# A change to a kernel

A Trainium2 kernel in raw Bass. Each change is traced through the code before it is run; then its result is given, and at the end why.

## The inputs

From the reference program:

~~~python
kernel_name = 'mk_early_fusion_d1_tok_img768_r4_d3c0bb'
~~~

The reference program's inputs, by name, type and shape:

~~~text
x: float32 [16, 3, 224, 224]
txt: float32 [16, 128, 192]
L0_tok_W: float32 [192, 768]
L0_tok_b: float32 [192]
L0_tok_class_token: float32 [192]
L0_tok_pos_emb: float32 [197, 192]
L0_attn_sc_token: float32 [1, 196, 192]
L0_attn_W_qkv: float32 [192, 576]
L0_attn_W_proj: float32 [192, 192]
L0_attn_b_proj: float32 [192]
L0_ffn_gate_w: float32 [8, 192]
L0_ffn_w1: float32 [8, 192, 768]
L0_ffn_b1: float32 [8, 768]
L0_ffn_w2: float32 [8, 768, 192]
L0_ffn_b2: float32 [8, 192]
~~~

## The kernel

This version passes the check below. Parts that the changes do not touch are left out, as marked.

~~~python
import concourse.bass as bass
from concourse import mybir
from contextlib import ExitStack
import numpy as np
F32 = mybir.dt.float32
F32R = mybir.dt.float32r
I32 = mybir.dt.int32
U32 = mybir.dt.uint32
ALU = mybir.AluOpType
ACT = mybir.ActivationFunctionType
AX = mybir.AxisListType
B, CH, IMG, P = 16, 3, 224, 16
G = IMG // P
D, H, DH = 192, 12, 16
TXT = 128
SC = 196
NPATCH = G * G
N = NPATCH + 1 + TXT
NP = N + 1
ROWS = [NPATCH // 2, NPATCH // 2 + 1, TXT]
FIRST = [0, ROWS[0], ROWS[0] + ROWS[1]]
NT = 3
SCR = SC // 2
KD = D // 2
HG = 4
NG = H // HG
KC5 = NT + 2
PX = 8
E, HID, TOPK = 8, 768, 2
T = B * N
BLK = 256
NBLK = (T * TOPK + E * (BLK - 1)) // BLK
REG = T + BLK
XROWS = E * REG + BLK
ROW = D + 1
SCALE = float(DH) ** -0.5
LN_EPS = 1e-5
SKIP = 1 << 20
KMAX, KEXP = 126, 128
UNITS = [s for s in range(30) if s % 5 != 4][:18]
def has(b):
    return not isinstance(b, int) or 0 <= b < B
def wait(eng, sem, value):
    if isinstance(value, int) and value <= 0:
        return
    eng.wait_ge(sem, value)
def hold(eng):
    eng.nop(nofuse=True)
def wait_nearest(eng, candidates):
    for b, sem, value in candidates:
        if has(b):
            wait(eng, sem, value)
            return
def run_steps(eng, step):
    for i in (-2, -1, 0):
        step(i, i % 2)
    with eng.Fori(1, B - 4, 2) as i:
        step(i, 1)
        step(i + 1, 0)
    for i in range(B - 3, B + 1):
        step(i, i % 2)
def build(nc, x, txt, tok_w, tok_b, cls, pos, sc_tok, w_qkv, w_proj, b_proj, gate_w, w1, b1, w2, b2, out, stop=None):
    eq_d = nc.dram_tensor("eq_d", [2, 2, 2, H, DH, NP], F32, kind="Internal").ap()
    em_d = nc.dram_tensor("em_d", [2, 2, H, NP], F32, kind="Internal").ap()
    ec_d = nc.dram_tensor("ec_d", [2, H, DH, SC], F32, kind="Internal").ap()
    xs_d = nc.dram_tensor("xs_d", [XROWS, ROW], F32, kind="Internal").ap()
    ys_d = nc.dram_tensor("ys_d", [TOPK * T, D], F32, kind="Internal").ap()
    keep = ExitStack()
    sb = lambda st, name, shape, dt=F32: st.enter_context(nc.sbuf_tensor(name, shape, dt))
    pb = lambda st, name, shape: st.enter_context(nc.psum_tensor(name, shape, F32))
    sem = lambda st, name: st.enter_context(nc.semaphore(name))
    with keep:
        hs = sb(keep, "hs", [128, B, NT, D])
        gw = sb(keep, "gw", [128, B, NT, TOPK])
        ident = sb(keep, "ident", [128, 128])
        base = sb(keep, "base", [128, NT + 1, E])
        attend = ExitStack()
        with attend:
# ... lines 79 to 86 left out
            halfneg = sb(attend, "halfneg", [128, NT])
            ids = sb(attend, "ids", [128, NT, TOPK])
            qs = [sb(attend, f"qs{p}", [KEXP, H, NP], F32R) for p in range(2)]
            ko = [sb(attend, f"ko{p}", [KEXP, H, NP], F32R) for p in range(2)]
# ... lines 91 to 94 left out
            img = sb(attend, "img", [KD, G, IMG])
            setup(nc, sb, pb, sem, locals())
            attention(nc, sb, pb, sem, locals())
        if stop == "attend":
            dump(nc, sem, hs, out)
            return
        routed = ExitStack()
        with routed:
            table = sb(routed, "table", [1, 2, NBLK], I32)
            routing(nc, sb, pb, sem, locals())
            experts(nc, sb, pb, sem, locals())
            combine(nc, sb, pb, sem, locals())
def dump(nc, sem, hs, out):
    with ExitStack() as st:
        done = sem(st, "dbg_done")
        block = st.enter_context(nc.Block())
        @block.sync
        def _(sp):
            store_rows(sp, out, hs, done)
            sp.wait_ge(done, 16 * 4 * B)
def store_rows(sp, out, hs, done):
    for b in range(B):
        sp.dma_start(out[b, 1:1 + ROWS[0], :], hs[0:ROWS[0], b, 0, :]).then_inc(done, 16)
        sp.dma_start(out[b, 1 + ROWS[0]:1 + NPATCH, :], hs[0:ROWS[0], b, 1, :]).then_inc(done, 16)
        sp.dma_start(out[b, 0:1, :], hs[ROWS[0]:ROWS[1], b, 1, :]).then_inc(done, 16)
        sp.dma_start(out[b, NPATCH + 1:N, :], hs[0:TXT, b, 2, :]).then_inc(done, 16)
def setup(nc, sb, pb, sem, t):
    hs, ident, base = t["hs"], t["ident"], t["base"]
# ... lines 123 to 125 left out
    with ExitStack() as st:
# ... lines 127 to 132 left out
        kcs = sb(st, "kcs", [KD, 2, 2, SC], F32R)
        ps = [pb(st, f"su{i}", [128, 512]) for i in range(4)]
        w_in, s_in, q_in, c_in, p_in, b_in, h_in = (sem(st, f"su_{n}") for n in
                                                    ("w_in", "s_in", "q_in", "c_in", "p_in", "b_in", "h_in"))
        zeroed, made, turned, copied = (sem(st, f"su_{n}") for n in ("zeroed", "made", "turned", "copied"))
        summed, hi_done, ec_out, kc_in, cls_in, w_perm = (sem(st, f"su_{n}") for n in
                                                          ("summed", "hi_done", "ec_out", "kc_in", "cls_in", "w_perm"))
        block = st.enter_context(nc.Block())
        JOBS = PX + 1 + 2 + 2 + 2
        @block.sync
        def _(sp):
            sp.dma_start(wraw[:, :, :], t["tok_w"].rearrange("(h e) d -> e h d", h=2)).then_inc(w_in, 16)
            sp.dma_start(graw[:, :], t["gate_w"]).then_inc(s_in, 16)
            sp.dma_start(sraw[:, :, :], t["sc_tok"][0].rearrange("(a p) d -> p a d", a=2)).then_inc(s_in, 16)
            sp.dma_start(wqkv[:, :, :], t["w_qkv"].rearrange("(c p) n -> p c n", c=2)).then_inc(q_in, 16)
            pos = t["pos"]
            sp.dma_start(posb[0:ROWS[0], :, :],
                         pos[1:1 + NPATCH, :].rearrange("(a p) d -> p a d", a=2)).then_inc(p_in, 16)
            sp.dma_start(posb[ROWS[0]:ROWS[1], 1:2, :], pos[0:1, :].unsqueeze(1)).then_inc(p_in, 16)
            tb = t["tok_b"].unsqueeze(0)
            sp.dma_start(bias[0:ROWS[0], 0, :], tb.broadcast_to([ROWS[0], D])).then_inc(p_in, 16)
            sp.dma_start(bias[0:ROWS[0], 1, :], tb.broadcast_to([ROWS[0], D])).then_inc(p_in, 16)
            sp.dma_start(bias[ROWS[0]:ROWS[1], 1, :], t["cls"].unsqueeze(0)).then_inc(p_in, 16)
            sp.dma_start(hs[:, :, 2, :], t["txt"].rearrange("b t d -> t b d")).then_inc(h_in, 16)
            sp.dma_start(wpj[0:KD, :, :], t["w_proj"].rearrange("(c p) n -> p c n", c=2)).then_inc(b_in, 16)
            sp.dma_start(wpj[KD:KD + 1, 1, :], t["b_proj"].unsqueeze(0)).then_inc(b_in, 16)
            sp.wait_ge(summed, 2)
            sp.dma_start(hs[ROWS[0]:ROWS[1], :, 1, :],
                         posb[ROWS[0]:ROWS[1], 1:2, :].broadcast_to([1, B, D])).then_inc(cls_in, 16)
            sp.wait_ge(summed, 4)
            for hl in range(2):
                sp.dma_start(ec_d[hl].rearrange("(c h) d n -> (h d) c n", c=2),
                             kcs[:, hl, :, :].bitcast(F32)).then_inc(ec_out, 16)
            sp.wait_ge(ec_out, 32)
            sp.wait_ge(zeroed, 10)
            for s, hl in enumerate((0, 1, 0)):
                sp.dma_start(kc[DH * s:DH * s + DH, :, :].bitcast(F32),
                             ec_d[hl].rearrange("h d n -> d h n")).then_inc(kc_in, 16)
            sp.wait_ge(kc_in, 48)
            sp.wait_ge(cls_in, 16)
            sp.wait_ge(b_in, 32)
            sp.wait_ge(h_in, 16)
        @block.gpsimd
        def _(pool):
            pool.memset(ident[:, :], 0.0).then_inc(zeroed, 1)
            pool.memset(ut[:, :], 0.0).then_inc(zeroed, 1)
            pool.wait_ge(zeroed, 2)
            pool.affine_select(out=ident[:, :], in_=ident[:, :], compare_op=ALU.not_equal, fill=1.0, base=0,
                               pattern=[[-1, 128]], channel_multiplier=1).then_inc(made, 1)
            pool.affine_select(out=ut[:, :], in_=ut[:, :], compare_op=ALU.is_ge, fill=1.0, base=0,
                               pattern=[[-1, 128]], channel_multiplier=1).then_inc(made, 1)
            pool.iota(iota8[:, :], pattern=[[1, E]], base=0, channel_multiplier=0,
                      allow_small_or_imprecise_dtypes=True).then_inc(made, 1)
            pool.iota(base[:, 0, :], pattern=[[REG, E]], base=0, channel_multiplier=0,
                      allow_small_or_imprecise_dtypes=True).then_inc(made, 1)
            for tile in range(NT):
                pool.iota(ids[:, tile, :], pattern=[[T, TOPK]], base=FIRST[tile], channel_multiplier=1,
                          allow_small_or_imprecise_dtypes=True).then_inc(made, 1)
            pool.memset(halfneg[:, :], -0.5).then_inc(made, 1)
            for p in range(2):
                pool.memset(qs[p][:, :, :].bitcast(F32), 0.0).then_inc(zeroed, 1)
                pool.memset(ko[p][:, :, :].bitcast(F32), 0.0).then_inc(zeroed, 1)
                pool.memset(va[p][:, :, :, :], 0.0).then_inc(zeroed, 1)
            pool.memset(kc[:, :, :].bitcast(F32), 0.0).then_inc(zeroed, 1)
            pool.memset(vc[:, :, :, :], 0.0).then_inc(zeroed, 1)
            pool.wait_ge(zeroed, 10)
            for n, one in enumerate((ko[0][64:KEXP, :, :].bitcast(F32), ko[1][64:KEXP, :, :].bitcast(F32),
                                     kc[64:KEXP, :, :].bitcast(F32), va[0][:, :, :, DH:DH + 1],
                                     va[1][:, :, :, DH:DH + 1], vc[:, :, :, DH:DH + 1])):
                pool.wait_ge(made, 8 + n)
                pool.memset(one, 1.0).then_inc(made, 1)
            pool.wait_ge(made, 14)
        @block.tensor
        def _(pe):
            pe.wait_ge(made, 1)
            pe.wait_ge(w_perm, 2)
            job = 0
            for i in range(PX):
                if job >= 4:
                    pe.wait_ge(copied, job - 3)
                for eh in range(2):
                    last = pe.transpose(ps[job % 4][0:KD, eh * KD:(eh + 1) * KD],
                                        wperm[:, eh, i, :, :].rearrange("e j c -> e (j c)"), ident[0:KD, 0:KD])
                last.then_inc(turned, 1)
                job += 1
            pe.wait_ge(s_in, 32)
            pe.wait_ge(copied, job - 3)
            for c in range(2):
                last = pe.transpose(ps[job % 4][0:KD, c * E:(c + 1) * E], graw[:, c * KD:(c + 1) * KD], ident[0:E, 0:E])
            last.then_inc(turned, 1)
            job += 1
            for c in range(2):
                pe.wait_ge(copied, job - 3)
                for a in range(2):
                    last = pe.transpose(ps[job % 4][0:KD, a * SCR:(a + 1) * SCR], sraw[:, a, c * KD:(c + 1) * KD],
                                        ident[0:SCR, 0:SCR])
                last.then_inc(turned, 1)
                job += 1
            pe.wait_ge(q_in, 16)
            pe.wait_ge(copied, job)
            for c in range(2):
                for kd in range(2):
                    last = pe.matmul(ps[job % 4][0:KD, 0:SC], wqkv[:, kd, D + c * KD:D + (c + 1) * KD], sct[:, kd, :],
                                     start=kd == 0, stop=kd == 1)
                last.then_inc(turned, 1)
                job += 1
            for a in range(2):
                for kd in range(2):
                    last = pe.matmul(ps[job % 4][0:SCR, 0:D], sct[:, kd, a * SCR:(a + 1) * SCR], wqkv[:, kd, 2 * D:3 * D],
                                     start=kd == 0, stop=kd == 1)
                last.then_inc(turned, 1)
                job += 1
            assert job == JOBS
        @block.scalar
        def _(act):
            job = 0
            for i in range(PX):
                act.wait_ge(turned, job + 1)
                act.activation(wp[:, i, :], ps[job % 4][0:KD, 0:D], ACT.Copy).then_inc(copied, 1)
                job += 1
            act.wait_ge(turned, job + 1)
            act.activation(gt[:, :, :], ps[job % 4][0:KD, 0:2 * E].rearrange("p (c e) -> p c e", c=2),
                           ACT.Copy).then_inc(copied, 1)
            job += 1
            for c in range(2):
                act.wait_ge(turned, job + 1)
                act.activation(sct[:, c, :], ps[job % 4][0:KD, 0:SC], ACT.Copy).then_inc(copied, 1)
                job += 1
            for c in range(2):
                act.wait_ge(turned, job + 1)
                act.activation(kcs[:, 0, c, :], ps[job % 4][0:KD, 0:SC], ACT.Copy).then_inc(hi_done, 1)
                job += 1
            act.wait_ge(zeroed, 10)
            act.wait_ge(made, 14)
            for a in range(2):
                act.wait_ge(turned, job + 1)
                act.activation(vc[:, a, :, 0:DH], ps[job % 4][0:SCR, 0:D].rearrange("p (h d) -> p h d", h=H),
                               ACT.Copy).then_inc(copied, 1)
                job += 1
            act.wait_ge(copied, JOBS - 2)
        @block.vector
        def _(dve):
            for p in range(2):
                dve.memset(xt[p][:, :, N:NP], 0.0)
            dve.wait_ge(w_in, 16)
            for eh in range(2):
                dve.tensor_copy(wperm[:, eh, :, :, :],
                                wraw[:, eh, :].rearrange("e (c j i) -> e i j c", j=2, i=PX)).then_inc(w_perm, 1)
            dve.wait_ge(p_in, 16 * 5)
            dve.tensor_tensor(posb[0:ROWS[0], 0, :], posb[0:ROWS[0], 0, :], bias[0:ROWS[0], 0, :],
                              ALU.add).then_inc(summed, 1)
            dve.tensor_tensor(posb[:, 1, :], posb[:, 1, :], bias[:, 1, :], ALU.add).then_inc(summed, 1)
            for c in range(2):
                dve.wait_ge(hi_done, c + 1)
                dve.tensor_tensor(kcs[:, 1, c, :], ps[(PX + 3 + c) % 4][0:KD, 0:SC], kcs[:, 0, c, :].bitcast(F32),
                                  ALU.subtract).then_inc(summed, 1)
            dve.wait_ge(summed, 4)
def attention(nc, sb, pb, sem, t):
# ... lines 291 to 294 left out
    with ExitStack() as st:
# ... lines 296 to 300 left out
        on = sb(st, "on", [128, NT, D])
# ... lines 302 to 305 left out
        mr = sb(st, "mr", [2 * H, NP], F32R)
        xa = sb(st, "xa", [128, NT, TOPK, ROW])
        x2t = sb(st, "x2t", [KD, 2, N])
        st1 = sb(st, "st1", [128, NT, 6])
# ... lines 310 to 315 left out
        topi = sb(st, "topi", [128, NT, E], U32)
        topf = sb(st, "topf", [128, NT, TOPK])
        msk = sb(st, "msk", [128, NT, TOPK, E])
        both = sb(st, "both", [128, NT, E])
        ex = sb(st, "ex", [128, NT, E])
        zsum = sb(st, "zsum", [128, NT])
        den = sb(st, "den", [128, NT])
        place = sb(st, "place", [128, NT, E])
        pick = sb(st, "pick", [128, NT, TOPK, E])
        slotf = sb(st, "slotf", [128, NT, TOPK])
        slot = sb(st, "slot", [128, NT, TOPK], I32)
        ps_s = [pb(st, f"ps_s{i}", [128, 2, 512]) for i in range(2)]
        ps_m = [pb(st, f"ps_m{i}", [128, 512]) for i in range(2)]
        ps_o = pb(st, "ps_o", [128, 512])
        ps_j = pb(st, "ps_j", [128, 512])
        S = {}
        for n in """img_in patch_done patch_used ln1_stat ln1_mv ln1_eps ln1_rstd xh_done xt_done xt_copied
                    qk_done qk_hi qk_split eq_out q_in k_in v_done v_copied
                    mx_filled mx_read mx_comb m_split mt_done mt_copied em_out m_in
# ... lines 335 to 338 left out
                    sent cleared""".split():
            S[n] = sem(st, n)
        g_in = [[sem(st, f"{n}_in{g}") for g in range(NG)] for n in "qk"]
        block = st.enter_context(nc.Block())
        @block.sync
        def _(sp):
            def load_image(b):
                for h in range(2):
                    for c in range(CH):
                        src = x[b, c].rearrange("(g y) w -> y g w", y=P)
                        r = h * CH * P + c * P
                        sp.dma_start(img[r:r + P, :, 0:IMG - PX * h], src[:, :, PX * h:IMG]).then_inc(S["img_in"], 16)
            def expand(b, par, g):
                hh = slice(HG * g, HG * g + HG)
                for qk, dst, order in ((0, qs[par], (0, 0, 1)), (1, ko[par], (0, 1, 0))):
                    for s, hl in enumerate(order):
                        sp.dma_start(dst[DH * s:DH * s + DH, hh, :].bitcast(F32),
                                     eq_d[par, qk, hl, hh].rearrange("h d n -> d h n")).then_inc(g_in[qk][g], 16)
# ... lines 357 to 395 left out
        def _(pool):
            def rstd(b, mv, rs, mv_done, eps_done, rstd_done):
                wait(pool, mv_done, 3 * b + 3)
                hold(pool)
                pool.tensor_scalar(rs[:, :], mv[:, :, 1], LN_EPS, None, ALU.add).then_inc(eps_done, 1)
                wait(pool, eps_done, b + 1)
                hold(pool)
                pool.tensor_tensor(rs[:, :], rs[:, :], halfneg[:, :], ALU.pow).then_inc(rstd_done, 1)
            def step(i, par):
                if has(i + 2):
                    rstd(i + 2, mv1, rs1, S["ln1_mv"], S["ln1_eps"], S["ln1_rstd"])
                if has(i - 1):
                    rstd(i - 1, mv2, rs2, S["ln2_mv"], S["ln2_eps"], S["ln2_rstd"])
                    for tile in range(NT):
                        wait(pool, S["xa_done"], 3 * (i - 1) + tile + 1)
                        hold(pool)
                        r = ROWS[tile]
                        pool.tensor_copy(xa[0:r, tile, 1, 0:D], xa[0:r, tile, 0, 0:D]).then_inc(S["xa_copied"], 1)
                    pool.tensor_copy(xa[:, :, :, D:ROW].bitcast(I32), ids[:, :, :].unsqueeze(3)).then_inc(S["xa_copied"], 1)
                    pool.tensor_scalar(ids[:, :, :], ids[:, :, :], float(N), None, ALU.add).then_inc(S["ids_next"], 1)
                    wait(pool, S["slot_done"], i)
                    wait(pool, S["xa_copied"], 4 * i)
                    hold(pool)
                    for tile in range(NT):
                        for k in range(TOPK):
                            r = ROWS[tile]
                            pool.indirect_dma_start(
                                xs_d, bass.IndirectOffsetOnAxis(ap=slot[0:r, tile, k:k + 1], axis=0),
                                xa[0:r, tile, k, :], None).then_inc(S["sent"], 16)
            run_steps(pool, step)
            pool.wait_ge(S["sent"], 16 * 6 * B)
        @block.scalar
        def _(act):
            def step(i, par):
                for s in range(30):
# ... lines 431 to 445 left out
                    if s in (10, 11) and has(i + 2):
                        c = s - 10
                        wait(act, S["xt_done"], 2 * (i + 2) + c + 1)
                        act.activation(xt[par][:, c, 0:N], ps_j[0:KD, 0:N], ACT.Copy).then_inc(S["xt_copied"], 1)
                    if s in (6, 7) and has(i - 1):
                        c = s - 6
# ... lines 452 to 478 left out
        def _(pe):
            def patches(i, tile, lo, hi_):
                for p in range(lo, hi_):
                    last = pe.matmul(ps_j[0:ROWS[0], tile * D:(tile + 1) * D],
                                     img[:, 7 * tile:7 * tile + 7, :].rearrange("k g (w q) -> k q (g w)", q=P)[:, p],
                                     wp[:, p, :], start=p == 0, stop=p == PX - 1)
                return last
            def turn(i, src, c, done):
                for tile in range(NT):
                    r = ROWS[tile]
                    last = pe.transpose(ps_j[0:KD, FIRST[tile]:FIRST[tile] + r], src(tile, r, c), ident[0:r, 0:r])
                last.then_inc(done, 1)
            def turn_outputs(b, g):
                pe.wait_ge(S["ot_copied"], 3 * b + g + 1)
                for tile in range(NT):
                    last = pe.transpose(ps_j[:, 128 * tile:128 * tile + 128], ots[:, FIRST[tile]:FIRST[tile] + 128],
                                        ident[:, :])
                last.then_inc(S["ot_turned"], 1)
            def values(i, tiles, par):
                for tile in tiles:
                    r = ROWS[tile]
                    for kd in range(2):
                        last = pe.matmul(ps_j[0:r, (tile % 2) * D:(tile % 2 + 1) * D],
                                         xt[1 - par][:, kd, FIRST[tile]:FIRST[tile] + r], wqkv[:, kd, 2 * D:3 * D],
                                         start=kd == 0, stop=kd == 1)
                last.then_inc(S["v_done"], 1)
# ... lines 505 to 518 left out
            def maxima(i, par, unit, fills):
# ... lines 520 to 525 left out
                for f in fills:
                    n = 3 * unit + f
                    bank = ps_m[n % 2]
                    wait(pe, S["mx_read"], 54 * b + n - 1)
                    for e in ((f,) if f < 2 else (0, 1)):
                        h = HG * g + 2 * pr + e
                        q = qs[1 - par][0:KMAX, h, FIRST[tile]:FIRST[tile] + r]
                        if f < 2:
                            last = pe.matmul(bank[0:r, 0:NP], q, ko[1 - par][0:KMAX, h, :], start=True, stop=True)
                        else:
                            last = pe.matmul(bank[0:r, e * SC:(e + 1) * SC], q, kc[0:KMAX, h, :], start=True, stop=True)
                    last.then_inc(S["mx_filled"], 1)
            def step(i, par):
                for s in range(30):
# ... lines 540 to 585 left out
                    if s in (10, 11) and has(i + 2):
# ... lines 587 to 590 left out
                        else:
                            pe.wait_ge(S["xt_copied"], 2 * (i + 2) + 1)
                        turn(i, lambda tile, r, c: xh[0:r, tile, c * KD:(c + 1) * KD], c, S["xt_done"])
                    if s in (13, 14) and has(i - 1):
                        c = s - 13
                        if c == 0:
                            pe.wait_ge(S["xa_done"], 3 * i)
                            wait_nearest(pe, [(i + 2, S["xt_copied"], 2 * (i + 2) + 2), (i - 1, S["h2_done"], 3 * i)])
                        else:
                            pe.wait_ge(S["x2t_copied"], 2 * (i - 1) + 1)
                        turn(i, lambda tile, r, c: xa[0:r, tile, 0, c * KD:(c + 1) * KD], c, S["x2t_done"])
                    if s == 15 and has(i):
                        wait_nearest(pe, [(i - 1, S["x2t_copied"], 2 * i), (i + 2, S["xt_copied"], 2 * (i + 2) + 2)])
                        turn_outputs(i, 0)
                    if s == 16 and has(i - 1):
# ... lines 606 to 614 left out
                    if s in (17, 18, 19, 21) and has(i + 2):
                        j = (17, 18, 19, 21).index(s)
                        if j == 0:
                            pe.wait_ge(S["xt_copied"], 2 * (i + 2) + 2)
                            wait_nearest(pe, [(i - 1, S["topi_done"], 3 * i), (i, S["on_done"], 3 * i + 1)])
                        elif j == 3:
# ... lines 621 to 664 left out
        def _(dve):
# ... lines 666 to 702 left out
            def step(i, par):
                for s in range(30):
# ... lines 705 to 720 left out
                        for tile in (0, 1) if s == 8 else (2,):
                            r = ROWS[tile]
                            dve.tensor_tensor(hs[0:r, b, tile, :], ps_j[0:r, (tile % 2) * D:(tile % 2 + 1) * D],
                                              hs[0:r, b, tile, :], ALU.add).then_inc(S["h2_done"], 1)
                        if s == 9:
                            wait(dve, S["h2_done"], 3 * b + 3)
                            wait(dve, S["ln2_rstd"], b)
                            stats(b, hs, st2, mv2, S["ln2_stat"], S["ln2_mv"])
                    if s == 8 and has(i + 2):
                        b = i + 2
                        wait(dve, S["ln1_rstd"], b + 1)
                        wait(dve, S["xt_done"], 2 * b)
                        for tile in range(NT):
                            r = ROWS[tile]
                            dve.tensor_scalar(xh[0:r, tile, :], hs[0:r, b, tile, :], mv1[0:r, tile, 0:1],
                                              rs1[0:r, tile:tile + 1], ALU.subtract, ALU.mult).then_inc(S["xh_done"], 1)
                    if s == 11 and has(i - 1):
                        b = i - 1
                        wait(dve, S["ln2_rstd"], b + 1)
                        wait(dve, S["sent"], 96 * b)
                        wait(dve, S["x2t_done"], 2 * b)
                        for tile in range(NT):
                            r = ROWS[tile]
                            dve.tensor_scalar(xa[0:r, tile, 0, 0:D], hs[0:r, b, tile, :], mv2[0:r, tile, 0:1],
                                              rs2[0:r, tile:tile + 1], ALU.subtract, ALU.mult).then_inc(S["xa_done"], 1)
                    if s == 15 and has(i):
                        norm_outputs(i, 0)
                    if s == 16 and has(i - 1):
                        b = i - 1
                        wait(dve, S["logit_done"], b + 1)
                        hold(dve)
                        for tile in range(NT):
                            r = ROWS[tile]
                            dve.max(top[0:r, tile, :], ps_j[0:r, tile * E:(tile + 1) * E]).then_inc(S["top_done"], 1)
                        for tile in range(NT):
                            r = ROWS[tile]
                            wait(dve, S["top_done"], 3 * b + tile + 1)
                            hold(dve)
                            dve.max_index(topi[0:r, tile, :], top[0:r, tile, :], ps_j[0:r, tile * E:(tile + 1) * E])\
                                .then_inc(S["topi_done"], 1)
                        wait(dve, S["topi_done"], 3 * b + 3)
                        dve.tensor_copy(topf[:, :, :], topi[:, :, 0:TOPK]).then_inc(S["topf_done"], 1)
                        wait(dve, S["topf_done"], b + 1)
                        full = [128, NT, TOPK, E]
                        dve.tensor_tensor(msk[:, :, :, :], iota8[:, :].unsqueeze(1).unsqueeze(1).broadcast_to(full),
                                          topf[:, :, :].unsqueeze(3).broadcast_to(full), ALU.is_equal)\
                            .then_inc(S["msk_done"], 1)
                        wait(dve, S["msk_done"], b + 1)
                        dve.tensor_tensor(both[:, :, :], msk[:, :, 0, :], msk[:, :, 1, :], ALU.add)\
                            .then_inc(S["both_done"], 1)
                    if s in (17, 18, 19, 21) and has(i + 2):
                        j = (17, 18, 19, 21).index(s)
                        wait(dve, S["qk_hi"], 4 * (i + 2) + j + 1)
                        dve.tensor_tensor(qp[:, j // 2, 1, j % 2, :], ps_j[0:KD, 0:NP],
                                          qp[:, j // 2, 0, j % 2, :].bitcast(F32), ALU.subtract)\
                            .then_inc(S["qk_split"], 1)
                    if s == 20 and has(i - 1):
                        b = i - 1
                        wait(dve, S["prefix_done"], b + 1)
                        for tile in range(NT):
                            wait(dve, S["base_step"], 4 * b + tile)
                            dve.tensor_tensor(base[:, tile + 1, :], ps_j[:, (NT + tile) * E:(NT + tile + 1) * E],
                                              base[:, tile, :], ALU.add).then_inc(S["base_step"], 1)
                        wait(dve, S["base_step"], 4 * b + NT)
                        dve.tensor_tensor(place[:, :, :], ps_j[:, 0:NT * E].rearrange("p (t e) -> p t e", t=NT),
                                          base[:, 0:NT, :], ALU.add).then_inc(S["place_done"], 1)
                        wait(dve, S["place_done"], b + 1)
                        dve.tensor_copy(base[:, 0, :], base[:, NT, :]).then_inc(S["base_step"], 1)
                        dve.tensor_tensor(pick[:, :, :, :], msk[:, :, :, :],
                                          place[:, :, :].unsqueeze(2).broadcast_to([128, NT, TOPK, E]), ALU.mult)\
                            .then_inc(S["pick_done"], 1)
                        wait(dve, S["pick_done"], b + 1)
                        dve.tensor_reduce(slotf[:, :, :], pick[:, :, :, :], AX.X, ALU.add).then_inc(S["slotf_done"], 1)
                        wait(dve, S["slotf_done"], b + 1)
                        wait(dve, S["sent"], 96 * b)
                        dve.tensor_copy(slot[:, :, :], slotf[:, :, :]).then_inc(S["slot_done"], 1)
                        dve.tensor_tensor(ex[:, :, :], top[:, :, :], top[:, :, 0:1].broadcast_to([128, NT, E]),
                                          ALU.subtract).then_inc(S["ex_sub"], 1)
                    if s == 22 and has(i + 1):
                        b = i + 1
                        wait(dve, S["mx_read"], 54 * b + 54)
                        wait(dve, S["mt_done"], b)
                        dve.tensor_reduce(negm[:, :, :].rearrange("p t h -> p (t h)"), mxp[:, :, :], AX.X, ALU.max,
                                          negate=True).then_inc(S["mx_comb"], 1)
                        wait(dve, S["mx_comb"], b + 1)
                        dve.tensor_copy(negm2[:, :, 0, :].bitcast(F32R), negm[:, :, :]).then_inc(S["m_split"], 1)
                        wait(dve, S["m_split"], 2 * b + 1)
                        dve.tensor_tensor(negm2[:, :, 1, :].bitcast(F32R), negm[:, :, :], negm2[:, :, 0, :],
                                          ALU.subtract).then_inc(S["m_split"], 1)
                    if s == 23 and has(i + 1):
                        b = i + 1
                        wait(dve, S["mt_done"], b + 1)
                        wait(dve, S["em_out"], 16 * b)
                        dve.tensor_copy(mr[:, 0:N], ps_j[0:2 * H, 0:N]).then_inc(S["mt_copied"], 1)
                    if s == 23 and has(i - 1):
                        b = i - 1
                        wait(dve, S["ex_done"], b + 1)
                        dve.tensor_reduce(zsum[:, :], ex[:, :, :], AX.X, ALU.add).then_inc(S["z_done"], 1)
                        wait(dve, S["z_done"], b + 1)
                        dve.scalar_tensor_tensor(out=den[:, :], in0=zsum[:, :], scalar=1e-9, in1=ex[:, :, 1],
                                                 op0=ALU.mult, op1=ALU.add).then_inc(S["den_a"], 1)
                        wait(dve, S["den_a"], b + 1)
                        dve.tensor_tensor(den[:, :], den[:, :], ex[:, :, 0], ALU.add).then_inc(S["den_done"], 1)
                        wait(dve, S["den_done"], b + 1)
                        dve.reciprocal(den[:, :], den[:, :]).then_inc(S["rden_done"], 1)
                        wait(dve, S["rden_done"], b + 1)
                        dve.tensor_tensor(gw[:, b, :, :], ex[:, :, 0:TOPK],
                                          den[:, :].unsqueeze(2).broadcast_to([128, NT, TOPK]), ALU.mult)\
                            .then_inc(S["gw_done"], 1)
                    if s == 25 and has(i):
                        norm_outputs(i, 1)
                    if s in UNITS and has(i + 1):
                        maxima(i + 1, UNITS.index(s), (2,))
            dve.memset(mxp[:, :, :], 0.0).then_inc(S["cleared"], 1)
            dve.memset(topi[:, :, :], 99).then_inc(S["cleared"], 1)
            dve.memset(top[:, :, :], 0.0).then_inc(S["cleared"], 1)
            dve.memset(mv1[:, :, :], 1.0).then_inc(S["cleared"], 1)
            dve.memset(mv2[:, :, :], 1.0).then_inc(S["cleared"], 1)
            dve.memset(mr[:, N:NP].bitcast(F32), 0.0).then_inc(S["cleared"], 1)
            dve.memset(ones[:, :], 1.0).then_inc(S["cleared"], 1)
            dve.memset(o2t[KD:KD + 1, :, :], 1.0).then_inc(S["cleared"], 1)
            dve.wait_ge(S["cleared"], 8)
            run_steps(dve, step)
            dve.wait_ge(S["gw_done"], B)
def routing(nc, sb, pb, sem, t):
    base, xs_d, table = t["base"], t["xs_d"], t["table"]
    with ExitStack() as st:
        zrow = sb(st, "zrow", [128, 2, ROW])
        start = sb(st, "start", [1, E])
        count = sb(st, "count", [1, E])
        counti = sb(st, "counti", [1, E], I32)
        nblk = sb(st, "nblk", [1, E])
        upto = sb(st, "upto", [1, E])
        skip = sb(st, "skip", [1, E])
        iblk = sb(st, "iblk", [1, NBLK])
        past = sb(st, "past", [1, NBLK, E])
        part = sb(st, "part", [1, NBLK, E])
        tabf = sb(st, "tabf", [1, 2, NBLK])
        nexti = sb(st, "nexti", [1, E], I32)
        made, chain, ready, listed, filled = (sem(st, f"ro_{n}") for n in ("made", "chain", "ready", "listed", "filled"))
        block = st.enter_context(nc.Block())
        @block.gpsimd
        def _(pool):
            pool.memset(zrow[:, :, 0:D], 0.0).then_inc(made, 1)
            pool.iota(zrow[:, :, D:ROW].bitcast(I32), pattern=[[0, 2], [0, 1]], base=SKIP,
                      channel_multiplier=0).then_inc(made, 1)
            pool.iota(start[:, :], pattern=[[REG, E]], base=0, channel_multiplier=0,
                      allow_small_or_imprecise_dtypes=True).then_inc(made, 1)
            pool.iota(iblk[:, :], pattern=[[1, NBLK]], base=0, channel_multiplier=0,
                      allow_small_or_imprecise_dtypes=True).then_inc(made, 1)
        @block.vector
        def _(dve):
            dve.wait_ge(made, 4)
            dve.tensor_copy(nexti[:, :], base[0:1, 0, :]).then_inc(ready, 1)
            dve.tensor_tensor(count[:, :], base[0:1, 0, :], start[:, :], ALU.subtract).then_inc(chain, 1)
            dve.wait_ge(chain, 1)
            dve.tensor_scalar(counti[:, :], count[:, :], float(BLK - 1), None, ALU.add).then_inc(chain, 1)
            dve.wait_ge(chain, 2)
            dve.tensor_scalar(counti[:, :], counti[:, :], BLK.bit_length() - 1, None, ALU.arith_shift_right)\
                .then_inc(chain, 1)
            dve.wait_ge(chain, 3)
            dve.tensor_copy(nblk[:, :], counti[:, :]).then_inc(chain, 1)
            dve.wait_ge(chain, 4)
            dve.tensor_scalar(skip[:, :], nblk[:, :], -float(BLK), float(REG), ALU.mult, ALU.add).then_inc(chain, 1)
            dve.tensor_copy(upto[:, 0:1], nblk[:, 0:1]).then_inc(chain, 1)
            for e in range(1, E):
                dve.wait_ge(chain, 5 + e)
                dve.tensor_tensor(upto[:, e:e + 1], nblk[:, e:e + 1], upto[:, e - 1:e], ALU.add).then_inc(chain, 1)
            dve.wait_ge(chain, 5 + E)
            full = [1, NBLK, E]
            dve.tensor_tensor(past[:, :, :], iblk[:, :].unsqueeze(2).broadcast_to(full),
                              upto[:, :].unsqueeze(1).broadcast_to(full), ALU.is_ge).then_inc(chain, 1)
            dve.wait_ge(chain, 6 + E)
            dve.tensor_tensor(part[:, :, :], past[:, :, :], skip[:, :].unsqueeze(1).broadcast_to(full), ALU.mult)\
                .then_inc(chain, 1)
            dve.tensor_reduce(tabf[:, 0, :], past[:, :, :], AX.X, ALU.add).then_inc(chain, 1)
            dve.wait_ge(chain, 7 + E)
            dve.tensor_reduce(tabf[:, 1, :], part[:, :, :], AX.X, ALU.add).then_inc(chain, 1)
            dve.wait_ge(chain, 9 + E)
            dve.tensor_scalar(tabf[:, 0, :], tabf[:, 0, :], float(E - 1), None, ALU.min).then_inc(chain, 1)
            dve.scalar_tensor_tensor(out=tabf[:, 1, :], in0=iblk[:, :], scalar=float(BLK), in1=tabf[:, 1, :],
                                     op0=ALU.mult, op1=ALU.add).then_inc(chain, 1)
            dve.wait_ge(chain, 11 + E)
            dve.tensor_scalar(tabf[:, 1, :], tabf[:, 1, :], float(E * REG), None, ALU.min).then_inc(chain, 1)
            dve.wait_ge(chain, 12 + E)
            dve.tensor_copy(table[:, :, :], tabf[:, :, :]).then_inc(listed, 1)
            dve.wait_ge(listed, 1)
        @block.sync
        def _(sp):
            sp.wait_ge(made, 2)
            sp.dma_start(xs_d[E * REG:XROWS, :].rearrange("(a p) n -> p a n", p=128), zrow[:, :, :]).then_inc(filled, 16)
            sp.wait_ge(ready, 1)
            for e in range(E):
                row = sp.value_load(nexti[0:1, e:e + 1], min_val=e * REG, max_val=e * REG + T)
                sp.dma_start(xs_d[bass.ds(row, BLK), :].rearrange("(a p) n -> p a n", p=128), zrow[:, :, :])\
                    .then_inc(filled, 16)
            sp.wait_ge(filled, 16 * (E + 1))
def experts(nc, sb, pb, sem, t):
    ident, xs_d, ys_d, table = t["ident"], t["xs_d"], t["ys_d"], t["table"]
    HC = HID // 128
    RING = 3
    with ExitStack() as st:
        xb = [sb(st, f"xb{p}", [128, 2, ROW]) for p in range(RING)]
        w1b = [sb(st, f"w1b{p}", [KD + 1, 2, HID]) for p in range(RING)]
        w2b = [sb(st, f"w2b{p}", [128, HC, D]) for p in range(RING)]
        b2b = [sb(st, f"b2b{p}", [128, D]) for p in range(RING)]
        xbt = [sb(st, f"xbt{p}", [KD + 1, 2, BLK]) for p in range(RING)]
        ht = [sb(st, f"ht{p}", [128, HC, BLK]) for p in range(RING)]
        yb = [sb(st, f"yb{p}", [128, 2, D]) for p in range(RING)]
        ps_t = pb(st, "ps_t", [128, 512])
        ps_h = [pb(st, f"ps_h{i}", [128, 512]) for i in range(3)]
        ps_y = [pb(st, f"ps_y{p}", [128, 512]) for p in range(RING)]
        x_in = [sem(st, f"x_in{p}") for p in range(RING)]
        w1_in = [sem(st, f"w1_in{p}") for p in range(RING)]
        w2_in = [sem(st, f"w2_in{p}") for p in range(RING)]
        xt_done, xt_copied, h_done, h_act, y_done, y_sum, y_sent, set_up = (
            sem(st, f"ex_{n}") for n in ("xt_done", "xt_copied", "h_done", "h_act", "y_done", "y_sum", "y_sent", "set_up"))
        block = st.enter_context(nc.Block())
        def after(blk, d=1):
            i, p, uses = blk
            return i + d, (p + d) % RING, uses + (p + d) // RING
        def run_blocks(eng, one):
            for i in range(RING):
                one((i, i, 0))
            turns = NBLK // RING
            with eng.Fori(1, turns - 1) as n:
                for p in range(RING):
                    one((n * RING + p, p, n))
            for i in range(RING * (turns - 1), NBLK):
                one((i, i % RING, i // RING))
        @block.sync
        def _(sp):
            def load(blk):
                i, p, uses = blk
                for done, per in ((xt_done, 1), (y_done, 1), (y_sum, 1), (y_sent, 32)):
                    wait(sp, done, per * (i - RING + 1))
                    hold(sp)
                e = sp.value_load(table[0:1, 0, bass.ds(i, 1)], min_val=0, max_val=E - 1)
                row = sp.value_load(table[0:1, 1, bass.ds(i, 1)], min_val=0, max_val=E * REG)
                sp.dma_start(xb[p][:, :, :], xs_d[bass.ds(row, BLK), :].rearrange("(a p) n -> p a n", p=128))\
                    .then_inc(x_in[p], 16)
                sp.dma_start(w1b[p][0:KD, :, :], t["w1"][bass.ds(e, 1)].rearrange("a (c p) n -> p (a c) n", c=2))\
                    .then_inc(w1_in[p], 16)
                sp.dma_start(w1b[p][KD:KD + 1, 1, :], t["b1"][bass.ds(e, 1), :]).then_inc(w1_in[p], 16)
                sp.dma_start(w2b[p][:, :, :], t["w2"][bass.ds(e, 1)].rearrange("a (c p) n -> p (a c) n", c=HC))\
                    .then_inc(w2_in[p], 16)
                sp.dma_start(b2b[p][:, :], t["b2"][bass.ds(e, 1), :].broadcast_to([128, D])).then_inc(w2_in[p], 16)
            run_blocks(sp, load)
        @block.tensor
        def _(pe):
            def turn(blk):
                i, p, uses = blk
                wait(pe, x_in[p], 16 * (uses + 1))
                wait(pe, xt_copied, i)
                for c in range(2):
                    for a in range(2):
                        last = pe.transpose(ps_t[0:KD, c * BLK + a * 128:c * BLK + a * 128 + 128],
                                            xb[p][:, a, c * KD:(c + 1) * KD], ident[:, :])
                last.then_inc(xt_done, 1)
            def up(blk):
                i, p, uses = blk
                wait(pe, xt_copied, i + 1)
                wait(pe, w1_in[p], 32 * (uses + 1))
                for m in range(HC):
                    bank = ps_h[m // 2]
                    if m % 2 == 0:
                        wait(pe, h_act, 3 * (i - 1) + m // 2 + 1)
                    for c in range(2):
                        last = pe.matmul(bank[:, (m % 2) * BLK:(m % 2 + 1) * BLK], w1b[p][0:KD + c, c, m * 128:(m + 1) * 128],
                                         xbt[p][0:KD + c, c, :], start=c == 0, stop=c == 1)
                    if m % 2:
                        last.then_inc(h_done, 1)
            def down(blk):
                i, p, uses = blk
                wait(pe, w2_in[p], 32 * (uses + 1))
                wait(pe, h_act, 3 * i + 3)
                wait(pe, y_sum, i - RING + 1)
                for a in range(2):
                    for m in range(HC):
                        last = pe.matmul(ps_y[p][:, a * D:(a + 1) * D], ht[p][:, m, a * 128:(a + 1) * 128],
                                         w2b[p][:, m, :], start=m == 0, stop=m == HC - 1)
                last.then_inc(y_done, 1)
            def one(blk):
                if isinstance(blk[0], int) and blk[0] == 0:
                    turn(blk)
                    up(blk)
                    turn(after(blk))
                    return
                up(blk)
                if not isinstance(blk[0], int) or blk[0] + 1 < NBLK:
                    turn(after(blk))
                down(after(blk, -1))
            run_blocks(pe, one)
            down((NBLK - 1, (NBLK - 1) % RING, (NBLK - 1) // RING))
        @block.scalar
        def _(act):
            def one(blk):
                i, p, uses = blk
                wait(act, y_done, i - RING + 1)
                for m in range(HC // 2):
                    wait(act, h_done, 3 * i + m + 1)
                    act.activation(ht[p][:, 2 * m:2 * m + 2, :], ps_h[m][:, :].rearrange("p (m n) -> p m n", m=2),
                                   ACT.Gelu).then_inc(h_act, 1)
            run_blocks(act, one)
        @block.vector
        def _(dve):
            def copy(blk):
                i, p, uses = blk
                wait(dve, xt_done, i + 1)
                wait(dve, h_done, 3 * (i - RING + 1))
                dve.tensor_copy(xbt[p][0:KD, :, :], ps_t[0:KD, :].rearrange("p (c n) -> p c n", c=2)).then_inc(xt_copied, 1)
            def finish(blk):
                i, p, uses = blk
                wait(dve, y_done, i + 1)
                wait(dve, w2_in[p], 32 * (uses + 1))
                wait(dve, y_sent, 32 * (i - RING + 1))
                dve.tensor_tensor(yb[p][:, :, :], ps_y[p][:, 0:2 * D].rearrange("p (a d) -> p a d", a=2),
                                  b2b[p][:, :].unsqueeze(1).broadcast_to([128, 2, D]), ALU.add).then_inc(y_sum, 1)
            def one(blk):
                if isinstance(blk[0], int) and blk[0] == 0:
                    copy(blk)
                    copy(after(blk))
                    return
                if not isinstance(blk[0], int) or blk[0] + 1 < NBLK:
                    copy(after(blk))
                finish(after(blk, -1))
            for p in range(RING):
                dve.memset(xbt[p][KD:KD + 1, :, :], 1.0).then_inc(set_up, 1)
            run_blocks(dve, one)
            finish((NBLK - 1, (NBLK - 1) % RING, (NBLK - 1) // RING))
        @block.gpsimd
        def _(pool):
            def one(blk):
                i, p, uses = blk
                wait(pool, y_sum, i + 1)
                hold(pool)
                for a in range(2):
                    pool.indirect_dma_start(
                        ys_d, bass.IndirectOffsetOnAxis(ap=xb[p][:, a, D:ROW].bitcast(I32), axis=0), yb[p][:, a, :], None,
                        bounds_check=TOPK * T - 1, oob_is_err=False).then_inc(y_sent, 16)
            run_blocks(pool, one)
            pool.wait_ge(y_sent, 32 * NBLK)
def combine(nc, sb, pb, sem, t):
    hs, gw, ys_d, out = t["hs"], t["gw"], t["ys_d"], t["out"]
    BUF = 4
    with ExitStack() as st:
        yl = [sb(st, f"yl{p}", [128, NT, TOPK, D]) for p in range(BUF)]
        y_in = [sem(st, f"yl_in{p}") for p in range(BUF)]
        half, summed, stored = (sem(st, f"co_{n}") for n in ("half", "summed", "stored"))
        block = st.enter_context(nc.Block())
        @block.sync
        def _(sp):
            def load(b, p):
                wait(sp, summed, NT * (b - BUF + 1))
                for tile in range(NT):
                    r = ROWS[tile]
                    rows = ys_d.rearrange("(k n) d -> n k d", k=TOPK)
                    at = b * N + FIRST[tile]
                    sp.dma_start(yl[p][0:r, tile, :, :], rows[bass.ds(at, r)] if not isinstance(b, int) else rows[at:at + r])\
                        .then_inc(y_in[p], 16)
            for b in range(B):
                load(b, b % BUF)
        @block.vector
        def _(dve):
            for b in range(B):
                p = b % BUF
                dve.wait_ge(y_in[p], 48 * (b // BUF + 1))
                for k in range(TOPK):
                    for tile in range(NT):
                        r = ROWS[tile]
                        if k:
                            dve.wait_ge(half, NT * b + tile + 1)
                        dve.scalar_tensor_tensor(out=hs[0:r, b, tile, :], in0=yl[p][0:r, tile, k, :],
                                                 scalar=gw[0:r, b, tile, k:k + 1], in1=hs[0:r, b, tile, :],
                                                 op0=ALU.mult, op1=ALU.add).then_inc(summed if k else half, 1)
        @block.scalar
        def _(act):
            for b in range(B):
                act.wait_ge(summed, NT * b + 2)
                act.dma_start(out[b, 1:1 + ROWS[0], :], hs[0:ROWS[0], b, 0, :]).then_inc(stored, 16)
                act.dma_start(out[b, 1 + ROWS[0]:1 + NPATCH, :], hs[0:ROWS[0], b, 1, :]).then_inc(stored, 16)
                act.dma_start(out[b, 0:1, :], hs[ROWS[0]:ROWS[1], b, 1, :]).then_inc(stored, 16)
                act.wait_ge(summed, NT * b + 3)
                act.dma_start(out[b, NPATCH + 1:N, :], hs[0:TXT, b, 2, :]).then_inc(stored, 16)
            act.wait_ge(stored, 16 * 4 * B)
_INS = ['x', 'txt', 'L0_tok_W', 'L0_tok_b', 'L0_tok_class_token', 'L0_tok_pos_emb', 'L0_attn_sc_token', 'L0_attn_W_qkv',
        'L0_attn_W_proj', 'L0_attn_b_proj', 'L0_ffn_gate_w', 'L0_ffn_w1', 'L0_ffn_b1', 'L0_ffn_w2', 'L0_ffn_b2']
def kernel(**inputs):
    import numpy as _np
    import concourse.bacc as _bacc
    from concourse import mybir as _mybir
    from concourse.bass_utils import run_bass_kernel_spmd as _run
    nc = _bacc.Bacc("TRN2", target_bir_lowering=False, num_devices=1)
    arrays, args = {}, []
    for name in _INS:
        a = _np.ascontiguousarray(inputs[name])
        arrays[f"in_{name}_dram"] = a
        args.append(nc.dram_tensor(f"in_{name}_dram", a.shape, _mybir.dt.from_np(a.dtype), kind="ExternalInput").ap())
    res = nc.dram_tensor("out_0_dram", (B, N, D), _mybir.dt.float32, kind="ExternalOutput").ap()
    build(nc, *args, res)
    r = _run(nc, [arrays], core_ids=[0])
    return r.results[0]["out_0_dram"]
~~~

## The check

Each version is built for the chip and then run in the instruction-level simulator with its race detector on. The run must end, and the outputs must be finite and agree with the reference within bounds. A version can fail by a data race, a semaphore race, a deadlock, NaN or inf, wrong values, a read of memory that it has not written, or a refusal by the build. The simulator fills memory that was never written with NaN and refuses most reads of bytes that still belong to an earlier tile.

## Change 1, to the kernel above

~~~diff
--- before.py
+++ after.py
@@ -918,7 +918,7 @@
 def experts(nc, sb, pb, sem, t):
     ident, xs_d, ys_d, table = t["ident"], t["xs_d"], t["ys_d"], t["table"]
     HC = HID // 128
-    RING = 3
+    RING = 4
     with ExitStack() as st:
         xb = [sb(st, f"xb{p}", [128, 2, ROW]) for p in range(RING)]
         w1b = [sb(st, f"w1b{p}", [KD + 1, 2, HID]) for p in range(RING)]
@@ -928,8 +928,8 @@
         ht = [sb(st, f"ht{p}", [128, HC, BLK]) for p in range(RING)]
         yb = [sb(st, f"yb{p}", [128, 2, D]) for p in range(RING)]
         ps_t = pb(st, "ps_t", [128, 512])
-        ps_h = [pb(st, f"ps_h{i}", [128, 512]) for i in range(3)]
-        ps_y = [pb(st, f"ps_y{p}", [128, 512]) for p in range(RING)]
+        ps_h = [[pb(st, f"ps_h{p}{m}", [128, 512]) for m in range(HC // 2)] for p in range(2)]
+        ps_y = pb(st, "ps_y", [128, 512])
         x_in = [sem(st, f"x_in{p}") for p in range(RING)]
         w1_in = [sem(st, f"w1_in{p}") for p in range(RING)]
         w2_in = [sem(st, f"w2_in{p}") for p in range(RING)]
@@ -982,9 +982,9 @@
                 wait(pe, xt_copied, i + 1)
                 wait(pe, w1_in[p], 32 * (uses + 1))
                 for m in range(HC):
-                    bank = ps_h[m // 2]
+                    bank = ps_h[p % 2][m // 2]
                     if m % 2 == 0:
-                        wait(pe, h_act, 3 * (i - 1) + m // 2 + 1)
+                        wait(pe, h_act, 3 * (i - 2) + m // 2 + 1)
                     for c in range(2):
                         last = pe.matmul(bank[:, (m % 2) * BLK:(m % 2 + 1) * BLK], w1b[p][0:KD + c, c, m * 128:(m + 1) * 128],
                                          xbt[p][0:KD + c, c, :], start=c == 0, stop=c == 1)
@@ -994,10 +994,10 @@
                 i, p, uses = blk
                 wait(pe, w2_in[p], 32 * (uses + 1))
                 wait(pe, h_act, 3 * i + 3)
-                wait(pe, y_sum, i - RING + 1)
+                wait(pe, y_sum, i)
                 for a in range(2):
                     for m in range(HC):
-                        last = pe.matmul(ps_y[p][:, a * D:(a + 1) * D], ht[p][:, m, a * 128:(a + 1) * 128],
+                        last = pe.matmul(ps_y[:, a * D:(a + 1) * D], ht[p][:, m, a * 128:(a + 1) * 128],
                                          w2b[p][:, m, :], start=m == 0, stop=m == HC - 1)
                 last.then_inc(y_done, 1)
             def one(blk):
@@ -1019,7 +1019,7 @@
                 wait(act, y_done, i - RING + 1)
                 for m in range(HC // 2):
                     wait(act, h_done, 3 * i + m + 1)
-                    act.activation(ht[p][:, 2 * m:2 * m + 2, :], ps_h[m][:, :].rearrange("p (m n) -> p m n", m=2),
+                    act.activation(ht[p][:, 2 * m:2 * m + 2, :], ps_h[p % 2][m][:, :].rearrange("p (m n) -> p m n", m=2),
                                    ACT.Gelu).then_inc(h_act, 1)
             run_blocks(act, one)
         @block.vector
@@ -1034,7 +1034,7 @@
                 wait(dve, y_done, i + 1)
                 wait(dve, w2_in[p], 32 * (uses + 1))
                 wait(dve, y_sent, 32 * (i - RING + 1))
-                dve.tensor_tensor(yb[p][:, :, :], ps_y[p][:, 0:2 * D].rearrange("p (a d) -> p a d", a=2),
+                dve.tensor_tensor(yb[p][:, :, :], ps_y[:, 0:2 * D].rearrange("p (a d) -> p a d", a=2),
                                   b2b[p][:, :].unsqueeze(1).broadcast_to([128, 2, D]), ALU.add).then_inc(y_sum, 1)
             def one(blk):
                 if isinstance(blk[0], int) and blk[0] == 0:
~~~

### Trace

1. The hunks, in order.
- `RING = 3` becomes 4. This adds a fourth copy of `xb`, `w1b`, `w2b`, `b2b`, `xbt`, `ht`, `yb`, and of the semaphores `x_in`, `w1_in`, `w2_in`. It changes `after`, `run_blocks` and every `i - RING + 1` wait.
- `ps_h` becomes two sets of three banks, and `ps_y` becomes one bank.
- `up` picks `ps_h[p % 2][m // 2]` and waits on `h_act` at `3 * (i - 2) + m // 2 + 1`.
- `down` waits on `y_sum` at `i` and writes the single `ps_y`.
- The Gelu reads `ps_h[p % 2][m]`.
- `finish` reads the single `ps_y`.

2. Space. PSUM: `ps_t` 1 + `ps_h` 6 + `ps_y` 1 = 8 tiles of 512 fp32. The Trainium skill, page "PSUM — Partial Sum Buffer", gives 8 banks of 2 KiB per partition, so this fills PSUM exactly. The attention banks belong to an `ExitStack` that closed earlier, and `routing` and `keep` hold none. The names `ps_h00` to `ps_h12` are distinct. SBUF per ring slot in bytes: 1544 + 6144 + 4608 + 768 + 2048 + 6144 + 1536 = 22792, so four slots take 91168. `hs` adds 36864, and the rest is small. The total is far below the limit.

3. Loop bounds. T = 16 × 325 = 5200, and NBLK = (10400 + 2040) // 256 = 48. Then `turns` = 12. The prologue runs blocks 0 to 3, `Fori(1, 11)` runs n = 1 to 10 (blocks 4 to 43), and the tail `range(44, 48)` runs the rest. Each block runs once. `after((4n, 0, n), -1)` gives p = 3 and uses = n − 1, which matches block 4n − 1. `after((4n+3, 3, n))` gives p = 0, uses = n + 1. RING is even, so `p % 2` equals `i % 2` for every block.

4. Can a symbolic wait value go negative inside the loop? The smallest loop index is i = 4. `up` waits 3·2 + 1 = 7. `down(after(blk, -1))` has block 3 and waits `y_sum` 3. `finish` for block 3 waits `y_sent` 32·0 = 0; the old code reached a symbolic 0 at block 2 in the same way, and a `>= 0` wait is met at once. `copy` of block 5 waits `h_done` 6. The load of block 4 waits 1, 1, 1, 32. None is negative. Prologue values at or below zero are integers that `wait` skips.

5. Reuse of `ps_h`. Is a bank overwritten while the Gelu of its previous user reads it? The Gelu of block j, step m, raises `h_act` to 3j + m + 1. The previous user of set `i % 2` is block i − 2, so bank m // 2 is free at `3 * (i - 2) + m // 2 + 1`, the value written. Block 0 waits −5, −4, −3 and block 1 waits −2, −1, 0, all skipped on fresh banks. Block 2 waits 1, 2, 3. Block 21 waits 58, 59, 60, the Gelus of block 19. Block 47 waits 136 to 138, those of block 45. The reader is guarded by `wait(act, h_done, 3 * i + m + 1)`, raised by the last matmul into that bank, and it uses the same `p % 2`. Both directions are ordered.

6. Accumulation. Within a bank the two groups (m even, m odd) run one after the other, each with `start=c == 0`; the second start clears bits after the first group has ended and leaves data alone. `ps_y` has the same form with `a` = 0, 1. Nothing here is altered.

7. The single `ps_y`. `down(i)` waits `y_sum >= i`; `finish(j)` raises `y_sum` to j + 1, so the wait means `finish(i - 1)` has read the bank. `down(0)` skips, `down(1)` waits 1, `down(20)` waits 20, `down(47)` waits 47. `finish(i)` waits `y_done >= i + 1`. Writer and reader alternate strictly on the bank.

8. Does the tighter wait close a cycle? PE order: turn0, up0, turn1, up1, turn2, down0, up2, turn3, down1, and so on. DVE order: copy0, copy1, copy2, finish0, copy3, finish1. `down(1)` needs finish0, which needs copy2 before it (`xt_done` 3 from turn2) and `y_done` 1 from down0; both stand before down1 on PE. In general `down(i-1)` needs `finish(i-2)`, preceded by `copy(i)`, needing `turn(i)`, issued in the previous trip. `copy(i)` also waits `h_done >= 3(i-3)`, long met. `finish(i-2)` waits `y_sent >= 32(i-5)`, from pool work on block i − 6, which needs only `y_sum` i − 5. `turn(i+1)` needs load(i+1), which waits `y_done`, `y_sum` at i − 2 and `y_sent` 32(i − 2): all concern block i − 3, whose `down` was issued in trip i − 2. At the end `down(47)` needs finish46, in DVE trip 47, which needs down46. The graph has no cycle.

9. SBUF ring guards. Load(i) overwrites the slot of block i − 4; `xt_done`, `y_done`, `y_sum` at i − 3 and `y_sent` at 32(i − 3) cover turn, down, finish and the scatter of that block. `w1b` is read by `up(i-4)`, which precedes `down(i-4)` on PE; the Trainium skill, page "TensorE: Matmul & The Clock Gate", states that matmuls end in program order, and `down` also waits on `h_act`. `ht[p]` is guarded by `y_done >= i - 3`, `xbt[p]` by `h_done >= 3(i-3)`, `yb[p]` by `y_sent`. Each matches block i − 4.

10. `y_sent` is shared by scatters of successive blocks. Can scatters of two blocks be in flight together and mix their counts? Pool issues block j after `y_sum >= j + 1`, without waiting on earlier scatters. A wait for 32(i − 3) targets blocks 0 to i − 4. In `finish(i)`, blocks up to i − 1 may have been issued, three beyond the target; before the change it was two. In the load, block i − 3 and i − 2 may also be in flight. The Trainium skill, page "DMA: Bandwidth & Descriptors", warns that a count shared by DMAs in flight can be filled by later ones. The printed lines add no guard, so this exposure is real. It is widened in degree, and the kind of wait is unchanged: the waits still fall on multiples of 32 from one issuing queue. How the race detector treats that is not stated by the Trainium skill. This is a residual risk and not a demonstrated failure.

11. The memset of `xbt[p][KD]` now covers four slots. It precedes copy0 on DVE, and `up` reads row KD only after `xt_copied >= i + 1`. Slot 3 is thus set four instructions or more before its reader's signal. The memset and the copy write different partitions. `set_up` has no waiter.

12. Weighing. Space fits, with PSUM at exactly 8 banks. The riskiest new access is the write of the single `ps_y` by `down`, closed by `wait(pe, y_sum, i)`, followed by the `ps_h` reuse, closed by the `h_act` wait of step 5. No deadlock appears. The shared `y_sent` count and the full PSUM remain minor risks. The forecast is a pass.

Verdict before the run: it passes the check (chance of passing: 88 in 100).

### Result

The version failed with a semaphore race.

~~~text
SemaphoreRace: Pool (I-8301) increments semaphore 213:ex_y_sent from 32 to 48 and is not ordered after SP (I-7074)'s wait for it >= 32, which can be met by Pool (I-8293) (incremented it to 16), Pool (I-8296) (incremented it to 32) and also by Pool (I-8296) (incremented it to 32) and this update: on hardware the wait may pass after either.
~~~

## Trying a fix

Step 10 found this fault. SP's wait for 32 is load(4)'s; Pool's update from 32 to 48 is block 1's first scatter. Since turn(4) now stands after down(1), nothing orders that scatter. One Pool wait before each block's scatters orders it, for finish's wait too.

~~~diff
--- before.py
+++ after.py
@@ -1054,4 +1054,5 @@
                 i, p, uses = blk
                 wait(pool, y_sum, i + 1)
+                wait(pool, y_sent, 32 * i)
                 hold(pool)
                 for a in range(2):
~~~

Block i's scatters now follow all increments up to 32 * i, so none can fill a count that load or finish awaits. Block 1 waits 32, block 47 waits 1504. Pool waits only for scatters it has already issued, so no cycle arises, and no memory or semaphore is added. The remaining risk is a fault hidden elsewhere; y_done and y_sum stay ordered by down's wait for y_sum at i. Chance of passing: 91 in 100.

The patched version passed the check.

The run confirms that the added Pool wait removes the race; the patched version was not run on a chip. It cures the fault but gives up the overlap of one block's scatters with the previous block's. The kernel with `RING = 3` did not have that overlap either, up to block 45: there block j's scatters followed `load(j + 2)`, which waits for 32 * j. One `y_sent` semaphore per slot would be another mend. "Since turn(4) now stands after down(1)" misleads: it stood there before too. What moved is the wait for 32, from `load(3)` to `load(4)`.

## Why change 1 failed

The rule comes from the Trainium skill, "DMA: Bandwidth & Descriptors": a later DMA's early engine completions can fill a shared count. A later increment is safe when it is ordered after the wait, or after the increments that the wait counted.

With `RING = 3` the first held: `finish(1)` came after `copy(3)`, `turn(3)` and so `load(3)`. The patch supplies the second.

A chip is exposed too (not run): `xb[0]` or `yb[0]` could be rewritten before block 0's scatter has completed.

The trace in hindsight. Step 10 found the place and misjudged it: "It is widened in degree, and the kind of wait is unchanged". It assumed that the passing kernel also had later scatters unordered with the wait in `load`. It had none. The DVE order `copy(after(blk))`, `finish(after(blk, -1))` puts the scatter of block j after `load(j + 2)`. `load(i)` awaits block i − RING, and the next block's scatter follows `load(i − RING + 3)`: that is `load(i)` for 3, but only `load(i − 1)` for 4. Step 8 used this chain for deadlock only.

"Block i − 3 and i − 2 may also be in flight" is half false: block i − 2 scatters after `load(i)`. The numbers three and two given for `finish(i)` are right, but at either depth `load(i)` has already waited for the same count before `finish(i)` does, so the wait in `load` decides. That the waits "fall on multiples of 32 from one issuing queue" is no protection, since nothing orders completions across the DMA engines. Step 9 trusted the `y_sent` count as covering block i − 4, and step 12 ranked the risk as minor. The patched version makes that count sound.

To carry over. When a ring is deepened and one semaphore counts the DMAs of all slots, check for each wait on it whether the next block's DMA is still ordered after that wait, or after the DMAs that the wait counted. Follow the chain of waits for both the old and the new depth.
